# A change to a kernel

A Trainium2 kernel in raw Bass. Each change is traced through the code before it is run; then its result is given, and at the end why.

## The inputs

The reference program's inputs, by name, type and shape:

~~~text
x: float32 [16, 56, 256]
ctx_2048: float32 [16, 1500, 256]
L0_attn_w_qkv: float32 [768, 256]
L0_attn_w_out: float32 [256, 256]
L0_attn_w_c1: float32 [64, 256]
L0_attn_w_c2: float32 [1, 64]
L0_xattn_wq: float32 [256, 256]
L0_xattn_bq: float32 [256]
L0_xattn_wkv: float32 [512, 256]
L0_xattn_bkv: float32 [512]
L0_xattn_wp: float32 [256, 256]
L0_xattn_bp: float32 [256]
L0_ffn_gate_w: float32 [256, 8]
L0_ffn_gate_b: float32 [8]
L0_ffn_w1: float32 [8, 256, 1024]
L0_ffn_b1: float32 [8, 1024]
L0_ffn_w2: float32 [8, 1024, 256]
L0_ffn_b2: float32 [8, 256]
~~~

## The kernel

This version passes the check below. Parts that the changes do not touch are left out, as marked.

~~~python
from contextlib import ExitStack
import math
import numpy as np
import concourse.bass as bass
from concourse import mybir
ALU = mybir.AluOpType
ACT = mybir.ActivationFunctionType
AX = mybir.AxisListType
F32 = mybir.dt.float32
F32R = mybir.dt.float32r
BF16 = mybir.dt.bfloat16
F16 = mybir.dt.float16
U32 = mybir.dt.uint32
I32 = mybir.dt.int32
B, S, D = 16, 56, 256
M = 1500
H, DH = 16, 16
E, F = 8, 1024
P = 128
CH = D // P
SP = 64
TILES = B * SP // P
# ... lines 23 to 26 left out
PAIRS = H // 2
QW = 2 * S
VW = DH + 1
CHUNKS, MC = 3, 500
# ... lines 31 to 33 left out
FT = F // P
A_STEPS = 15
GT = 2 * B * S // P + E - 1
REGION = B * S // P
XT = E * REGION + GT - 2 * B * S // P
DUMP = XT * P
ROUTE = 14
EARLY = 5
XW = D + 4
# ... lines 43 to 45 left out
W_UP = 32.0
# ... lines 47 to 49 left out
BANK_O = 5
BANK_KV = 6
XG_BANK, H_BANK = 0, 1
Y_BANKS = (6, 5)
BANK_A = 7
W_BANKS = ((BANK_S + 1, BANK_S + 2), (BANK_T, BANK_T + 1))
def decoder_layer(nc, x_tok, x_T, ctx_T, w_qkv_T, w_out_T, wq, bq_row, w_kv_T, bk_col, bv_row, wp, bp_row,
                  gate_w, gate_b_row, w1, b1, w2, b2, rope_cos, rope_sin, head_mask, pair_mask, causal, ident, iota_row, sel,
                  before, valid, dump, iota_tiles, out):
    with ExitStack() as ctx:
        def sb(name, shape, dt=F32):
            return ctx.enter_context(nc.sbuf_tensor(name, shape, dt))[:]
        def sem(name):
            return ctx.enter_context(nc.semaphore(name))
        ps = ctx.enter_context(nc.psum_tensor("ps", [P, 8, 512], F32))
        id32 = sb("id32", [P, P])
# ... lines 66 to 73 left out
        before16 = sb("before16", [P, P], BF16)
        ones16 = sb("ones16", [P, P], BF16)
# ... lines 76 to 85 left out
        e_tab = sb("e_tab", [P, GT], I32)
# ... lines 87 to 101 left out
        zeros = sb("zeros", [P, XW])
# ... lines 103 to 118 left out
        g_den = sb("g_den", [P, 4])
        g_rec = sb("g_rec", [P, 4])
        g_gate = sb("g_gate", [P, 4])
        g_spare = sb("g_spare", [P, 4])
        g_token = sb("g_token", [P, 4], U32)
        whole = sb
        attention = ExitStack()
        def sb(name, shape, dt=F32):
            return attention.enter_context(nc.sbuf_tensor(name, shape, dt))[:]
# ... lines 128 to 140 left out
        a_x = sb("a_x", [P, D])
        a_xT = sb("a_xT", [P, CH, P])
# ... lines 143 to 155 stand in the diff
        v_sb = sb("v_sb", [P, 2, M // MT, H, VW])
        cos_sb = sb("cos_sb", [P, DH])
# ... lines 158 to 165 left out
        id_f16 = sb("id_f16", [P, QW], F16)
        nm_row = sb("nm_row", [P, KA + 1], F16)
# ... lines 168 to 210 left out
        w_am = sm[:, 0:CH, 0:2]
        w_s = sm[:, CH:2 * CH, 0:2]
# ... lines 213 to 234 stand in the diff
        dec_in = sem("dec_in")
        small_in = sem("small_in")
# ... lines 237 to 326 left out
        p_dve = sem("p_dve")
        p_pe = sem("p_pe")
# ... lines 329 to 343 stand in the diff
        y_lo_done = sem("y_lo_done")
        row_kept = sem("row_kept")
# ... lines 346 to 348 left out
        spare_zeroed = sem("spare_zeroed")
        scattered = sem("scattered")
        scattered_last = sem("scattered_last")
# ... lines 352 to 358 stand in the diff
        tx_done = sem("tx_done")
        xgT_done = sem("xgT_done")
        m1_done = sem("m1_done")
        b1_out = sem("b1_out")
        gelu_done = sem("gelu_done")
        m2_done = sem("m2_done")
        y_ready = sem("y_ready")
# ... lines 366 to 370 left out
        f_rstd = sem("f_rstd")
        f_out = [sem(f"f_out{q}") for q in range(TILES // 2)]
# ... lines 373 to 378 stand in the diff
        FOR_KV = [(wkv_raw, w_kv_T), (bk_sb[:], bk_col), (bv_b[:], bv_row)]
        FOR_DEC = [(wqkv_sb[:], w_qkv_T), (cos_sb[:], rope_cos), (sin_sb[:], rope_sin), (id32[:], ident),
# ... lines 381 to 386 left out
        W_GRID, W_INT, W_SCALED = (2, 10), (6, 17), 17
        UNIT = ((0, 0), (0, 2), (0, 1), (0, 3), (1, 2), (1, 0), (2, 0), (1, 3), (1, 1), (2, 2), (2, 3), (2, 1))
# ... lines 389 to 394 stand in the diff
            return ps[:, H_BANK + t // 2, D * (t % 2):D * (t % 2) + D]
        def key_place(par, c, g):
            return g if g == 1 else 2 * ((par + c) % 2)
# ... lines 398 to 413 left out
        at = {}
        @block.vector
        def _(dve):
            V = nc.vector
            dve.wait_ge(kv_in, 16 * len(FOR_KV))
            V.tensor_scalar(bk_sb[:], bk_sb[:], W_UP, None, ALU.mult).then_inc(bk_scaled, 1)
            V.tensor_scalar(wkv_hi[:], wkv_raw, W_UP, None, ALU.mult).then_inc(set_dve, 1)
            dve.wait_ge(set_dve, 1)
            V.scalar_tensor_tensor(wkv_lo[:], wkv_raw, W_UP, wkv_hi[:], ALU.mult, ALU.subtract).then_inc(set_dve, 1)
            def weights_grid(n):
# ... lines 424 to 431 left out
                V.tensor_tensor(w_t[n], w_nat[n], rs.unsqueeze(2).to_broadcast(shape), ALU.mult).then_inc(set_dve, 1)
            def weights_int8(n):
# ... lines 434 to 437 left out
                V.tensor_scalar(w_int[n], w_t[n], ROUND + 127.0, ROUND, ALU.min, ALU.subtract).then_inc(set_dve, 1)
                for c in range(CH):
                    V.tensor_scalar(w_diag[n][:, c], id32[:], w_s[:, c, n:n + 1], None, ALU.mult).then_inc(set_dve, 1)
# ... lines 441 to 446 left out
            def unit_step(b, par, u):
                c, g = UNIT[u]
                if g in KEYS:
# ... lines 450 to 452 left out
                    V.scalar_tensor_tensor(k_two[:, i, 1], ps[:, BANK_KV, 0:MC], bk_sb[:, g:g + 1], k_two[:, i, 0],
                                           ALU.add, ALU.subtract).then_inc(unit_out, 1)
# ... lines 455 to 573 left out
            def b_step(k, t):
# ... lines 575 to 661 left out
            def ends_of(counts):
                src = counts
                for i, step in enumerate((1, 2, 4)):
                    own(V.tensor_tensor(scan_e[:, i % 2, 4:], scan_e[:, src, 4:], scan_e[:, src, 4 - step:4 + E - step], ALU.add))
                    settle()
                    src = i % 2
# ... lines 668 to 696 left out
            def late_table():
                late = slice(EARLY, GT)
                few = slice(0, GT - EARLY)
                shape = [P, GT - EARLY, E]
                own(V.tensor_scalar(n_late[:], ps[:, BANK_A, E:2 * E], 1.0 / P, (P - 1.0) / P - 0.5 + 0.5 / P, ALU.mult, ALU.add))
                settle()
                own(V.tensor_scalar(n_late[:], n_late[:], ROUND, ROUND, ALU.add, ALU.subtract))
                settle()
                own(V.tensor_tensor(scan_e[:, 2, 4:], n_late[:], taken[:, 0:E], ALU.subtract))
                own(V.tensor_tensor(shift[:], taken[:, 1:E + 1], taken[:, 0:E], ALU.subtract))
                settle()
                own(V.tensor_tensor(n_late[:], shift[:], scan_e[:, 2, 4:], ALU.subtract))
                ends = ends_of(2)
                own(V.tensor_tensor(e_cmp[:], iota_t[:, few].unsqueeze(2).to_broadcast(shape),
                                    ends.unsqueeze(1).to_broadcast(shape), ALU.is_ge))
                settle()
                own(V.tensor_reduce(e_sum[:, late], e_cmp[:], AX.X, ALU.add))
                own(V.tensor_tensor(e_done[:], e_cmp[:], n_late[:].unsqueeze(1).to_broadcast(shape), ALU.mult))
                settle()
                own(V.tensor_scalar(e_tab[:, late], e_sum[:, late], E - 1.0, None, ALU.min))
                own(V.tensor_reduce(t_done[:, late], e_done[:], AX.X, ALU.add))
                own(V.scalar_tensor_tensor(t_row[:, late], e_sum[:, late], float(REGION), iota_t[:, few], ALU.mult, ALU.add))
                settle()
                own(V.scalar_tensor_tensor(r_tab[:, late], t_row[:, late], taken[:, 0:1], t_done[:, late], ALU.add, ALU.add))
                at["late tiles known"] = n[0]
# ... lines 722 to 767 left out
            V.tensor_tensor(ctx_lo[:, 0], ctx_raw[:, 0], ctx_hi[:, 0], ALU.subtract).then_inc(ctx_lo_done, 1)
# ... lines 769 to 793 left out
            V.tensor_scalar(base8[:], iota8[:], float(REGION * P), None, ALU.mult).then_inc(set_dve, 1)
# ... lines 795 to 806 left out
            for it in range(1, TILES - 1):
                batch(2 * it, 0, it, it + 1, True, it - 1)
                batch(2 * it + 1, 1, it, it + 1, True, it - 1)
            batch(B - 2, 0, TILES - 1, None, True, TILES - 2)
            batch(B - 1, 1, TILES - 1, None, False, TILES - 2)
            def xgT_step(g):
# ... lines 813 to 829 stand in the diff
                V.reciprocal(g_rec[:, one], g_den[:, one]).then_inc(gate_step, 1)
                dve.wait_ge(gate_step, 5 * g + 4)
                V.tensor_tensor(g_gate[:, one], g_num[:, one], g_rec[:, one], ALU.mult).then_inc(gate_step, 1)
            def y_step(g):
                q = g % 4
                e = dve.value_load(e_tab[0:1, g:g + 1], min_val=0, max_val=E - 1)
# ... lines 836 to 849 stand in the diff
            o_step(last)
            xgT_step(1)
# ... lines 852 to 887 stand in the diff
                                    ALU.add, ALU.is_equal).then_inc(hot_made, 1)
            def y_parts(k):
                g = GT - 2 + k
                dve.wait_ge(y_ready, g + 1)
                V.tensor_copy(y_hi[:, k], y_sb[:, g % 2]).then_inc(y_hi_done, 1)
                dve.wait_ge(y_hi_done, k + 1)
                V.tensor_tensor(y_lo[:, k], y_sb[:, g % 2], y_hi[:, k].bitcast(F32), ALU.subtract).then_inc(y_lo_done, 1)
# ... lines 895 to 907 stand in the diff
            h_lo_step(GT - 1, slice(4, FT), 1)
            y_step(GT - 2)
            y_parts(0)
            hot_step(1)
            y_step(GT - 1)
            y_parts(1)
            def normalise(q):
                dve.wait_ge(f_rstd, q + 1)
                for t in (2 * q, 2 * q + 1):
                    V.tensor_scalar(o_all[:, t], last_sum(t), mv8[:, t, 0:1], sm[:, 5, t:t + 1],
                                    ALU.subtract, ALU.mult).then_inc(f_out[q], 1)
            for q in range(TILES // 2):
                two = slice(2 * q, 2 * q + 2)
# ... lines 921 to 934 left out
        def _(sp):
            for dst, src in FOR_KV:
                sp.dma_start(dst, src[:]).then_inc(kv_in, 16)
            def load_x(t, first=False):
                if not first:
                    sp.wait_ge(a_y_done, t)
                sp.dma_start(a_x[:], x_tok[bass.ds(t, 1)].rearrange("a p n -> (a p) n")).then_inc(x_in, 16)
                sp.dma_start(a_xT[:], x_T[bass.ds(t, 1)].rearrange("a p c n -> (a p) c n")).then_inc(x_in, 16)
            def load_ctx(b, j, c, first=False):
                if not first:
                    sp.wait_ge(ctx_lo_done, CHUNKS * b + c - 1)
                sp.dma_start(ctx_raw[:, (CHUNKS * j + c) % 2], ctx_T[bass.ds(b, 1), c].rearrange("a p c n -> (a p) c n")).then_inc(ctx_in[(CHUNKS * j + c) % 2], 16)
# ... lines 947 to 957 left out
            for dst, src in FOR_DEC:
                sp.dma_start(dst, src[:]).then_inc(dec_in, 16)
            for n, src in enumerate((wq, wp)):
                sp.dma_start(w_nat[n], src[:]).then_inc(w_nat_in, 16)
            load_ctx(0, 0, 1, True)
            for dst, src in SMALL:
                sp.dma_start(dst, src[:]).then_inc(small_in, 16)
# ... lines 965 to 967 left out
            sp.dma_start(k_st[KS:KA].rearrange("p a r n -> p (a r) n")[:, 1:, 0:M],
                         k_st[KS:KA, 0, 0:1, 0:M].to_broadcast([KA - KS, 2 * PAIRS - 1, M])).then_inc(ones_in, 16)
# ... lines 970 to 979 left out
            def clear(rows, done, it, q):
                sp.dma_start(rows[bass.ds(it, 1), :, 2 * q:2 * q + 2].rearrange("a p e n -> (a p) e n"),
                             zeros[:].unsqueeze(1).to_broadcast([P, 2, XW])).then_inc(done, 16)
            def keep_x2(t, kept):
                sp.wait_ge(b_x2_kept, kept)
                sp.dma_start(sums_tiles[bass.ds(t, 1)].rearrange("a p n -> (a p) n"),
                             acc[:, bass.ds(t, 1)].rearrange("p a n -> p (a n)")).then_inc(sums_set, 16)
            def two_batches(it, first=False, last=False):
                for j in range(2):
                    b, b_next = 2 * it + 1 + j, 2 * it + 2 + j
                    for u in KEY_UNITS:
                        if u == 8 and j == 1 and not last:
                            load_x(it + 2)
                        keys(b, 1 - j, u)
                        if u == 0 and j == 0 and not first:
# ... lines 995 to 1000 stand in the diff
                            load_ctx(b_next, j, (0, 5, 8).index(u))
            two_batches(0, first=True)
# ... lines 1003 to 1030 stand in the diff
                    sp.wait_ge(row_read, g - 1)
                sp.dma_start(xg[:, g % 2], xs_tiles[rows].rearrange("a p n -> (a p) n")).then_inc(xg_in[g % 2], 16)
            sp.wait_ge(st_done, CHUNKS * PAIRS * (B - 1))
            sp.wait_ge(p_dve, at["early tiles known"])
# ... lines 1035 to 1041 left out
            sp.dma_start(b2_all[:], b2.unsqueeze(0).to_broadcast([P, E, D])).then_inc(b2_in, 16)
            for g in range(2, EARLY):
# ... lines 1044 to 1046 left out
            sp.dma_start(sums_tiles[TILES - 1], acc[:, TILES - 1]).then_inc(sums_last, 16)
            sp.wait_ge(p_dve, at["late tiles known"])
            sp.wait_ge(spare_zeroed, 16)
            sp.wait_ge(scattered_last, 16 * 2)
# ... lines 1051 to 1057 stand in the diff
            for q in range(TILES // 2):
                two = slice(2 * q, 2 * q + 2)
# ... lines 1060 to 1064 left out
        def _(pool):
# ... lines 1066 to 1068 left out
            nc.gpsimd.memset(ones16[:], 1.0).then_inc(set_pool, 1)
            nc.gpsimd.memset(zeros[:], 0.0).then_inc(set_pool, 1)
# ... lines 1071 to 1079 left out
            nc.gpsimd.memset(v_sb[:, 0, :, :, DH:VW], W_UP).then_inc(set_pool, 1)
# ... lines 1081 to 1091 left out
            def kbd_step(t, batches=(0, 1)):
                pool.wait_ge(a_qkT_done, t + 1)
                for g in range(CH):
                    for j in batches:
                        nc.gpsimd.tensor_tensor(
                            a_kbd[:, j, g],
                            a_qkT[:, CH + g, SP * j:SP * j + SP].unsqueeze(1).to_broadcast([P, HG, SP]),
                            hmask[:].unsqueeze(2).to_broadcast([P, HG, SP]), ALU.mult).then_inc(a_kbd_done, 1)
# ... lines 1100 to 1102 left out
            def b_rstd_step(t):
                pool.wait_ge(b_ln, 3 * t + 3)
                nc.gpsimd.tensor_tensor(b_rstd[:], b_ve[:], neg_half[:, 0:1], ALU.pow).then_inc(b_rstd_done, 1)
            def qbd_step(t, j, h, first=False):
                if j == 0:
                    pool.wait_ge(a_qlo_done, 2 * t + h + 1)
                if not first and h == 0:
                    pool.wait_ge(st_done, CHUNKS * PAIRS * (2 * t + j - 1))
                nc.gpsimd.tensor_tensor(
# ... lines 1112 to 1117 stand in the diff
            nc.gpsimd.tensor_copy(id_f16[:], id32[:, 0:QW]).then_inc(set_pool, 1)
            kbd_step(0, (1,))
            pool.wait_ge(small_in, 16 * len(SMALL))
            nc.gpsimd.tensor_copy(before16[:], before32).then_inc(set_pool, 1)
# ... lines 1122 to 1125 left out
            qbd_step(0, 0, 1, True)
            for h in range(2):
# ... lines 1128 to 1133 stand in the diff
                    scatter(it - 2)
                if it > 0:
# ... lines 1136 to 1147 stand in the diff
                for h in range(2):
                    qbd_step(it + 1, 1, h)
            def scatter(t):
                pool.wait_ge(tail_set, 5)
                pool.wait_ge(route, ROUTE * t + 3)
                nc.gpsimd.tensor_tensor(rows_all[:, t, D + 1:D + 2], euler[:], r_gap[:], ALU.pow).then_inc(p_pool, 1)
                pool.wait_ge(xs_zeroed, 16 * 4 * min(t + 1, REGION))
                pool.wait_ge(route, ROUTE * t + 13)
                pool.wait_ge(p_pool, t + 1)
                pool.wait_ge(b_x2_kept, t + 1)
                for k in range(2):
                    nc.gpsimd.indirect_dma_start(
                        out=xs, out_offset=bass.IndirectOffsetOnAxis(ap=slot_scatter[:, t, k:k + 1], axis=0),
                        in_=rows_all[:, t], in_offset=None).then_inc(scattered if t < TILES - 1 else scattered_last, 16)
# ... lines 1162 to 1172 stand in the diff
            ctx_lo_step(B - 1, 1, 1)
            scatter(TILES - 3)
# ... lines 1175 to 1185 stand in the diff
            for q in range(TILES // 2):
                two = slice(2 * q, 2 * q + 2)
# ... lines 1188 to 1190 left out
        def _(act):
            def copy(dst, src):
                return nc.scalar.copy(dst, src)
            def weights_step(n):
                act.wait_ge(set_pe, 2 * n + 2)
                copy((wqqT, wpqT)[n][:], ps[:, W_BANKS[n][0]].bitcast(BF16)[:, 0:CH * D].rearrange("p (c n) -> p c n", c=CH)).then_inc(set_act, 1)
                act.wait_ge(set_pe, 2 * n + 3)
                copy((swq_b, swp_b)[n][:], ps[:, W_BANKS[n][1], 0:D]).then_inc(set_act, 1)
# ... lines 1199 to 1218 left out
            def row_step(b, par, p):
                act.wait_ge(row_done, PAIRS * b + p + 1)
                copy(qbd[KS:KA, par, p].rearrange("p h s -> p (h s)"),
                     ps[KS:KA, BANK_T + CHUNKS * p % 2, TPC * QW:TPC * QW + S].bitcast(F16)).then_inc(row_out, 1)
            def exp_step(b, p, g):
                n = CHUNKS * p + g
                act.wait_ge(st_done, CHUNKS * PAIRS * b + n + 1)
                nc.scalar.activation(pT[0:MT, (PAIRS * b + p) % 3, TPC * g:TPC * g + TPC],
                                     ps[0:MT, BANK_T + n % 2, 0:TPC * QW].rearrange("p (t n) -> p t n", t=TPC),
                                     ACT.Exp, scale=1.0 / W_UP).then_inc(exp_done, 1)
            def oT_step(b, half):
                act.wait_ge(pv_done, PAIRS * b + 4 * half + 4)
                copy(oT_sb[:, b % 2, 4 * half:4 * half + 4], ps[:, BANK_O, 0:4 * QW].rearrange("p (c n) -> p c n", c=4)).then_inc(oT_done, 1)
            def a_step(k, t):
                if k == 1:
                    act.wait_ge(a_v_done, t + 1)
                    for j in range(2):
                        for hp in range(2):
                            src = ps[SP * j:SP * j + SP, BANK_A, 0:D].rearrange("p (r h d) -> p r h d", r=PAIRS, h=2)
                            copy(a_vb[SP * hp:SP * hp + SP, :, j, DH * hp:DH * hp + DH], src[:, :, hp]).then_inc(a_vb_done, 1)
                elif k == 2:
                    act.wait_ge(a_tqk_done, t + 1)
                    copy(a_qkT, ps[:, home(k, t)].rearrange("p (c n) -> p c n", c=4)).then_inc(a_qkT_done, 1)
# ... lines 1242 to 1244 left out
                elif k in (5, 6):
                    act.wait_ge(a_tp_done, 2 * t + k - 4)
                    copy(a_pT[:, 4 * (k - 5):4 * (k - 5) + 4], ps[:, home(k, t)].rearrange("p (c n) -> p c n", c=4)).then_inc(a_pT_done, 1)
                elif k == 8:
                    act.wait_ge(a_to_done, t + 1)
                    copy(a_oT, ps[:, BANK_A, 0:D].rearrange("p (c n) -> p c n", c=CH)).then_inc(a_oT_done, 1)
# ... lines 1251 to 1260 left out
            def b_step(k, t):
                if k == 1:
                    act.wait_ge(b_toq_done, t + 1)
                    copy(b_oqT, ps[:, BANK_A].bitcast(BF16)[:, 0:D].rearrange("p (c n) -> p c n", c=CH)).then_inc(b_oqT_done, 1)
                elif k == 4:
                    act.wait_ge(b_tx2_done, t + 1)
                    copy(b_x2T, ps[:, BANK_A, 0:D].rearrange("p (c n) -> p c n", c=CH)).then_inc(b_x2T_done, 1)
                    copy(acc[:, bass.ds(t, 1)].rearrange("p a n -> p (a n)"), b_x2).then_inc(b_x2_kept, 1)
# ... lines 1269 to 1321 left out
            copy(b1_col[:].rearrange("p e f -> p (e f)"), ps[:, W_BANKS[1][1], D:D + E * FT]).then_inc(b1_out, 1)
# ... lines 1323 to 1333 left out
            nc.scalar.activation(warm[:], b1_col[:, 0, 0:1], ACT.Gelu_apprx_tanh)
            def gelu_half(g, i):
                par = g % 2
                if i == 0:
                    act.wait_ge(p_dve, at["early tiles known"] if g < EARLY else at["late tiles known"])
                e = act.value_load(e_tab[0:1, g:g + 1], min_val=0, max_val=E - 1)
                if g >= 2:
                    act.wait_ge(m2_done, g - 1)
# ... lines 1342 to 1378 stand in the diff
                for t in (2 * q, 2 * q + 1):
                    nc.scalar.activation(o_all[:, t], last_sum(t), ACT.Identity, bias=sm[:, 6, t:t + 1]).then_inc(f_centre, 1)
                for t in (2 * q, 2 * q + 1):
                    act.wait_ge(f_centre, t + 1 - q)
                    nc.scalar.activation(o_all[:, t], o_all[:, t], ACT.Copy, scale=sm[:, 5, t:t + 1]).then_inc(f_out[q], 1)
        @block.tensor
        def _(pe):
            mm = nc.tensor.matmul
            def transpose(dst, src, n):
                return nc.tensor.transpose(dst, src, (id16 if src.dtype == BF16 else id32)[0:n, 0:n])
            def weights_step(n):
# ... lines 1390 to 1402 left out
                mm(ps[:, W_BANKS[n][1], 0:D], ones[:], w_diag[n].rearrange("p c n -> p (c n)"), start=True, stop=True).then_inc(set_pe, 1)
            SPLIT = ((0, 0), (0, 1), (1, 0))
# ... lines 1405 to 1570 left out
            def b_step(k, t, beside=False):
                A = ps[:, BANK_A]
                if k == 1:
                    if beside:
                        pe.wait_ge(a_masked, 2 * t + 6)
                    elif t == TILES - 1:
                        pe.wait_ge(p_dve, at["early tiles known"])
                    pe.wait_ge(b_oq_done, t + 1)
                    for c in range(CH):
                        last = transpose(A.bitcast(BF16)[:, P * c:P * c + P], b_oq[:, P * c:P * c + P], P)
                    last.then_inc(b_toq_done, 1)
                elif k == 2:
                    if beside:
                        pe.wait_ge(a_masked, 2 * t + 6)
                    pe.wait_ge(b_oqT_done, t + 1)
                    for c in range(CH):
                        last = mm(A[:, 0:D], b_oqT[:, c], wpqT[:, c], start=(c == 0), stop=(c == CH - 1))
                    last.then_inc(b_p_done, 1)
                elif k == 4:
                    if beside:
                        pe.wait_ge(a_oT_done, t + 3)
                    pe.wait_ge(b_x2_done, t + 1)
                    for c in range(CH):
                        last = transpose(A[:, P * c:P * c + P], b_x2[:, P * c:P * c + P], P)
                    last.then_inc(b_tx2_done, 1)
                elif k == 5:
                    if beside:
                        pe.wait_ge(a_y_done, t + 3)
                    pe.wait_ge(b_x2T_done, t + 1)
                    for c in range(CH):
                        last = mm(A[:, 0:E], b_x2T[:, c], gw_sb[:, c], start=(c == 0), stop=(c == CH - 1))
                    last.then_inc(b_gate_done, 1)
                elif k == 7:
                    if beside:
                        pe.wait_ge(a_q1_done, t + 3)
                    pe.wait_ge(route, ROUTE * t + 7)
                    last = mm(A[:, 0:E], before16[:], oh16[:], start=True, stop=(t == 0))
                    if t > 0:
                        last = mm(A[:, 0:E], ones16[:], ohsum[:], start=False, stop=True)
                    last.then_inc(p_pe, 1)
# ... lines 1611 to 1615 left out
            def batch(b, j, t_next, units_on, t_before):
                for slot in range(1, PAIRS + 1):
# ... lines 1618 to 1645 left out
                    else:
# ... lines 1647 to 1655 left out
                        if t_next is None and PAIRS * j + slot == 11:
                            mm(ps[:, BANK_KV, 0:E], ones16[:], oh16[:], start=True, stop=False)
                            mm(ps[:, BANK_KV, 0:E], ones16[:], ohsum[:], start=False, stop=True).then_inc(count_early, 1)
# ... lines 1659 to 1681 left out
            for it in range(1, TILES - 1):
                batch(2 * it, 0, it + 1, True, it - 1)
                batch(2 * it + 1, 1, it + 1, True, it - 1)
            batch(B - 2, 0, None, True, TILES - 2)
            batch(B - 1, 1, None, False, TILES - 2)
            def expert_of(g):
                return pe.value_load(e_tab[0:1, g:g + 1], min_val=0, max_val=E - 1)
            def tx(g):
                if g == 0:
# ... lines 1691 to 1743 stand in the diff
            for p in (PAIRS - 2, PAIRS - 1):
                pv(B - 1, 1, p)
# ... lines 1746 to 1788 stand in the diff
                    pe.wait_ge(y_lo_done, k + 1)
                    mm(last_sum(t), token_hot[:, k, t], y_hi[:, k], start=False, stop=False)
# ... lines 1791 to 1796 stand in the diff
            spread(0, 1)
# ... lines 1798 to 1803 left out
def dump_rows():
    row, tile, choice = np.ogrid[0:P, 0:TILES, 0:2]
    return np.where(row % SP < S, 0, DUMP + (choice * TILES + tile) * P + row).astype(np.float32)
# ... lines 1807 to 1855 left out
~~~

## The check

Each version is built for the chip and then run in the instruction-level simulator with its race detector on. The run must end, and the outputs must be finite and agree with the reference within bounds. A version can fail by a data race, a semaphore race, a deadlock, NaN or inf, wrong values, a read of memory that it has not written, or a refusal by the build. The simulator fills memory that was never written with NaN and refuses most reads of bytes that still belong to an earlier tile.

## Change 1, to the kernel above

~~~diff
--- before.py
+++ after.py
@@ -143,13 +143,11 @@
         a_xqT = sb("a_xqT", [P, CH, P], BF16)
         wkv_hi = sb("wkv_hi", [P, CH, 2 * D], F16)
         wkv_lo = sb("wkv_lo", [P, CH, 2 * D], F16)
-        sb("beside_wkv", [P, CH, D], F32)
-        sb("beside_wkv2", [P, CH, D], F32)
+        w_hl = sb("w_hl", [P, 2, F], F16)
         ctx_raw = sb("ctx_raw", [P, 2, CH, MC])
         ctx_hi = sb("ctx_hi", [P, 2, CH, MC], F16)
-        sb("beside_ctx", [P, CH, MC])
         ctx_lo = sb("ctx_lo", [P, 2, CH, MC], F16)
-        sb("beside_ctx2", [P, CH, MC])
+        w_raw = sb("w_raw", [P, 2, F])
         k_st = sb("k_st", [KA, 2, PAIRS, M + 4], F16)
         k_two = sb("k_two", [P, CH + 1, 2, MC], F16)
         q_st = sb("q_st", [KS, PAIRS, P], F16)
@@ -213,22 +211,23 @@
         w_rs = sm[:, 2 * CH:3 * CH, 0:2]
         attention.close()
         sb = whole
-        w2_sb = sb("w2_sb", [P, E, FT, D])
-        sb("to_keys", [P, 496])
-        w1_sb = sb("w1_sb", [P, 2, CH, F])
+        w2_sb = sb("w2_sb", [P, E, 2, 2 * F], F16)
+        sb("to_keys", [P, 544])
+        w1_sb = sb("w1_sb", [P, 2, CH, 2 * F], F16)
         xg = sb("xg", [P, 2, XW])
-        xgT = sb("xgT", [P, 2, CH, P])
+        xgT_hi = sb("xgT_hi", [P, 2, CH, P], F16)
+        xgT_lo = sb("xgT_lo", [P, 2, CH, P], F16)
         y_sb = sb("y_sb", [P, 2, D])
-        w2_hi = sb("w2_hi", [P, 2, FT, D], F32R)
-        h_hi = sb("h_hi", [P, 2, FT, P], F32R)
-        sb("to_values", [P, 248])
+        to_odd = sb("to_odd", [P, 376])
+        h_hi = sb("h_hi", [P, 2, FT, P], F16)
+        h_lo = sb("h_lo", [P, 2, FT, P], F16)
+        acc_odd = sb("acc_odd", [P, TILES, D])
+        sb("to_values", [P, 1920])
         b2_all = sb("b2_all", [P, E, D])
         hT = sb("hT", [P, 2, FT, P])
         g_b2 = sb("g_b2", [P, 4, D])
         token_row = sb("token_row", [P, P])
         token_hot = sb("token_hot", [P, 2, TILES, P], F32R)
-        w2_lo = sb("w2_lo", [P, 2, FT, D], F32R)
-        h_lo = sb("h_lo", [P, 2, FT, P], F32R)
         y_hi = sb("y_hi", [P, 2, D], F32R)
         y_lo = sb("y_lo", [P, 2, D], F32R)
         kv_in = sem("kv_in")
@@ -329,15 +328,16 @@
         p_pool = sem("p_pool")
         count_early = sem("count_early")
         w2_in = sem("w2_in")
-        w2_ahead = sem("w2_ahead")
         route = sem("route")
         w1_in = [sem(f"w1_in{i}") for i in range(2)]
         xs_zeroed = sem("xs_zeroed")
         sums_set = sem("sums_set")
         sums_last = sem("sums_last")
         row_made = sem("row_made")
-        w2_hi_done = sem("w2_hi_done")
-        w2_lo_done = sem("w2_lo_done")
+        raw_in = [sem(f"raw_in{k}") for k in range(2)]
+        w_parts_made = sem("w_parts_made")
+        w_parts_out = sem("w_parts_out")
+        odd_in = sem("odd_in")
         h_hi_done = sem("h_hi_done")
         h_lo_done = sem("h_lo_done")
         y_hi_done = sem("y_hi_done")
@@ -352,7 +352,7 @@
         xg_in = [sem(f"xg_in{i}") for i in range(2)]
         b1_in = sem("b1_in")
         b2_in = sem("b2_in")
-        added = sem("added")
+        added = [sem(f"added{k}") for k in range(2)]
         gate_step = sem("gate_step")
         gate_done = sem("gate_done")
         row_read = sem("row_read")
@@ -373,6 +373,10 @@
         k_dram = nc.dram_tensor("k_dram", (CH + 1, P, 2, MC), F16).ap()
         xs = nc.dram_tensor("xs", (DUMP + 2 * TILES * P, XW), F32).ap()
         sums = nc.dram_tensor("sums", ((TILES + 1) * P, D), F32).ap()
+        sums_odd = nc.dram_tensor("sums_odd", ((TILES + 1) * P, D), F32).ap()
+        w1_parts = nc.dram_tensor("w1_parts", (E, CH, P, 2 * F), F16).ap()
+        w2_parts = nc.dram_tensor("w2_parts", (E, 2, P, 2 * F), F16).ap()
+        odd_tiles = sums_odd.rearrange("(t p) n -> t p n", p=P)
         sums_tiles = sums.rearrange("(t p) n -> t p n", p=P)
         xs_tiles = xs[0:DUMP].rearrange("(g p) n -> g p n", p=P)
         xs_rows = xs[0:E * REGION * P].rearrange("(e i p) n -> i p e n", e=E, i=REGION)
@@ -389,6 +393,10 @@
         KEY_UNITS = [u for u in range(UNITS) if UNIT[u][1] in KEYS]
         C_FREE = (9 - UNITS, 0, 4)
         W2_AHEAD = (1, 2, 1, 1, 2, 1)
+        PIECES = [(2, e, i) for e in range(E // 2) for i in range(2)] + [(1, e, i) for e in range(E) for i in range(CH)] \
+            + [(2, e, i) for e in range(E // 2, E) for i in range(2)]
+        def adds_before(g):
+            return (g + 1) // 2 if g % 2 else g // 2
         def home(k, t):
             return BANK_S if t == 0 and k in (2, 4, 6) else BANK_A
         def last_sum(t):
@@ -813,17 +821,20 @@
                 dve.wait_ge(tx_done, g + 1)
                 if g < 2:
                     dve.wait_ge(st_done, CHUNKS * PAIRS * (B - 1))
-                V.tensor_copy(xgT[:, g % 2], ps[:, XG_BANK, 0:D].rearrange("p (c n) -> p c n", c=CH)).then_inc(xgT_done, 1)
+                src = ps[:, XG_BANK, 0:D].rearrange("p (c n) -> p c n", c=CH)
+                V.tensor_copy(xgT_hi[:, g % 2], src).then_inc(xgT_done, 1)
+                dve.wait_ge(xgT_done, 2 * g + 1)
+                V.tensor_tensor(xgT_lo[:, g % 2], src, xgT_hi[:, g % 2], ALU.subtract).then_inc(xgT_done, 1)
             def gate(g):
                 row, q = xg[:, g % 2], g % 4
                 one = slice(q, q + 1)
                 if g == EARLY:
                     dve.wait_ge(p_dve, at["late tiles known"])
-                if g > EARLY:
-                    dve.wait_ge(added, 16 * (g - 3))
+                if g >= 4:
+                    dve.wait_ge(added[g % 2], 16 * (g // 2 - 1))
                 V.scalar_tensor_tensor(g_num[:, one], row[:, D + 2:D + 3], e_sum[:, g:g + 1], row[:, D + 1:D + 2],
                                        ALU.is_equal, ALU.max).then_inc(gate_step, 1)
-                V.tensor_scalar(g_den[:, one], row[:, D + 1:D + 2], 1.0, None, ALU.add).then_inc(gate_step, 1)
+                V.tensor_scalar(g_den[:, one], row[:, D + 1:D + 2], 1.0, W_UP, ALU.add, ALU.mult).then_inc(gate_step, 1)
                 V.tensor_scalar(g_spare[:, one], row[:, D:D + 1], 0.5, p_back[:, 2:3], ALU.is_lt, ALU.mult).then_inc(gate_step, 1)
                 dve.wait_ge(gate_step, 5 * g + 3)
                 V.scalar_tensor_tensor(g_token[:, one], row[:, D:D + 1], -1.0, g_spare[:, one], ALU.add, ALU.max).then_inc(row_read, 1)
@@ -836,14 +847,17 @@
                 if g == 0:
                     dve.wait_ge(b2_in, 16)
                 dve.wait_ge(gate_step, 5 * g + 5)
-                V.tensor_scalar(g_b2[:, q], b2_all[:, bass.ds(e, 1)].rearrange("p a n -> p (a n)"), g_gate[:, q:q + 1], None,
-                                ALU.mult).then_inc(gate_done, 1)
+                V.tensor_scalar(g_b2[:, q], b2_all[:, bass.ds(e, 1)].rearrange("p a n -> p (a n)"), g_gate[:, q:q + 1], W_UP,
+                                ALU.mult, ALU.mult).then_inc(gate_done, 1)
                 dve.wait_ge(gate_done, g + 1)
                 dve.wait_ge(m2_done, g + 1)
                 if g > 1:
-                    dve.wait_ge(added, 16 * (g - 1))
+                    dve.wait_ge(added[g % 2], 16 * (g // 2))
                 V.scalar_tensor_tensor(y_sb[:, g % 2], ps[:, Y_BANKS[g % 2], 0:D], g_gate[:, q:q + 1], g_b2[:, q],
                                        ALU.mult, ALU.add).then_inc(y_ready, 1)
+            def h_lo_step(g, fs=slice(0, FT), half=0):
+                dve.wait_ge(h_hi_done, g + 1 + half)
+                V.tensor_tensor(h_lo[:, g % 2, fs], hT[:, g % 2, fs], h_hi[:, g % 2, fs], ALU.subtract).then_inc(h_lo_done, 1)
             last = TILES - 1
             xgT_step(0)
             gate(0)
@@ -852,36 +866,31 @@
             gate(1)
             b_tail(0, last)
             b_tail(1, last)
-            y_step(0)
+            h_lo_step(0)
             b_step(2, last)
             b_tail(2, last)
+            xgT_step(2)
             b_tail(3, last)
-            xgT_step(2)
             gate(2)
-            y_step(1)
+            h_lo_step(1)
+            y_step(0)
             b_step(5, last)
             b_step(6, last)
             dve.wait_ge(p_pe, TILES + 1)
             b_step(7, last)
             xgT_step(3)
+            h_lo_step(2)
+            late_table()
+            y_step(1)
             gate(3)
-            late_table()
-            y_step(2)
             xgT_step(4)
             gate(4)
-            y_step(3)
+            y_step(2)
+            h_lo_step(3)
             xgT_step(EARLY)
             gate(EARLY)
-            y_step(EARLY - 1)
-            def w2_lo_step(g):
-                e = dve.value_load(e_tab[0:1, g:g + 1], min_val=0, max_val=E - 1)
-                dve.wait_ge(w2_hi_done, g - EARLY + 1)
-                V.tensor_tensor(w2_lo[:, g % 2], w2_sb[:, bass.ds(e, 1)].rearrange("p a f n -> p (a f) n"),
-                                w2_hi[:, g % 2].bitcast(F32), ALU.subtract).then_inc(w2_lo_done, 1)
-            def h_lo_step(g, fs=slice(0, FT), half=0):
-                dve.wait_ge(h_hi_done, g - EARLY + 1 + half)
-                V.tensor_tensor(h_lo[:, g % 2, fs], hT[:, g % 2, fs], h_hi[:, g % 2, fs].bitcast(F32),
-                                ALU.subtract).then_inc(h_lo_done, 1)
+            y_step(3)
+            h_lo_step(EARLY - 1)
             def hot_step(k):
                 for t in range(TILES):
                     V.tensor_scalar(token_hot[:, k, t], token_row[:], float(P * t + 1), xg[:, (GT - 2 + k) % 2, D:D + 1],
@@ -895,13 +904,10 @@
             for g in range(EARLY, GT):
                 if g + 1 < GT:
                     xgT_step(g + 1)
-                w2_lo_step(g)
-                if g + 1 < GT:
                     gate(g + 1)
                 if g < GT - 1:
                     h_lo_step(g)
-                    if g > EARLY:
-                        y_step(g - 1)
+                    y_step(g - 1)
             dve.wait_ge(row_kept, 1)
             hot_step(0)
             h_lo_step(GT - 1, slice(0, 4), 0)
@@ -995,6 +1001,8 @@
                             sp.wait_ge(xs_zeroed, 16 * 4 * it)
                         if u in (0, 2, 8, 11) and j == 0:
                             clear(xs_rows, xs_zeroed, it, (0, 2, 8, 11).index(u))
+                        if u == 11 and j == 1:
+                            sp.dma_start(odd_tiles[bass.ds(it, 1)].rearrange("a p n -> (a p) n"), zeros[:, 0:D]).then_inc(sums_set, 16)
                         if u == 2 and j == 1 and not first:
                             keep_x2(it - 1, it)
                         if u in (0, 5, 8):
@@ -1003,28 +1011,31 @@
             with sp.Fori(1, TILES - 2) as it:
                 two_batches(it)
             two_batches(TILES - 2, last=True)
-            sp.dma_start(xs_tiles[E * REGION:].rearrange("g p n -> p g n"),
-                         zeros[:].unsqueeze(1).to_broadcast([P, XT - E * REGION, XW])).then_inc(spare_zeroed, 16)
-            sp.dma_start(sums_tiles[TILES], zeros[:, 0:D]).then_inc(sums_set, 16)
-            half = FT // 2
-            ahead = [(e, f) for e in range(E // 2) for f in (0, half)]
+            ahead = [(e, i) for e in range(E // 2) for i in range(2)]
             sp.wait_ge(a_qlo_done, 2 * TILES)
             sp.wait_ge(a_x1_kept, TILES)
             for u, pieces in zip(KEY_UNITS, W2_AHEAD):
                 keys(B - 1, 1, u)
-                for e, f in ahead[:pieces]:
-                    sp.dma_start(w2_sb[:, e, f:f + half], w2[e, :, f:f + half]).then_inc(w2_ahead, 16)
+                sp.wait_ge(w_parts_out, 16 * E)
+                for e, i in ahead[:pieces]:
+                    sp.dma_start(w2_sb[:, e, i], w2_parts[e, i]).then_inc(w2_in, 16)
                 ahead = ahead[pieces:]
             sp.wait_ge(unit_done, UNITS * B)
             sp.wait_ge(ctx_lo_done, CHUNKS * B)
+            sp.wait_ge(w_parts_out, 16 * len(PIECES))
             for e in range(E // 2, E):
-                sp.dma_start(w2_sb[:, e], w2[e]).then_inc(w2_in, 16)
+                sp.dma_start(w2_sb[:, e], w2_parts[e].rearrange("i p n -> p i n")).then_inc(w2_in, 16)
+            sp.dma_start(xs_tiles[E * REGION:].rearrange("g p n -> p g n"),
+                         zeros[:].unsqueeze(1).to_broadcast([P, XT - E * REGION, XW])).then_inc(spare_zeroed, 16)
+            sp.dma_start(sums_tiles[TILES], zeros[:, 0:D]).then_inc(sums_set, 16)
+            for t in (TILES - 1, TILES):
+                sp.dma_start(odd_tiles[t], zeros[:, 0:D]).then_inc(sums_set, 16)
             keep_x2(TILES - 2, TILES - 1)
             def load_w1(g):
                 e = sp.value_load(e_tab[0:1, g:g + 1], min_val=0, max_val=E - 1)
                 if g >= 2:
                     sp.wait_ge(m1_done, 2 * g - 2)
-                sp.dma_start(w1_sb[:, g % 2], w1[bass.ds(e, 1)].rearrange("a p c n -> (a p) c n")).then_inc(w1_in[g % 2], 16)
+                sp.dma_start(w1_sb[:, g % 2], w1_parts[bass.ds(e, 1)].rearrange("a c p n -> p (a c) n")).then_inc(w1_in[g % 2], 16)
             def load_xg(g):
                 rows = bass.ds(sp.value_load(r_tab[0:1, g:g + 1], min_val=0, max_val=XT - 1), 1)
                 if g >= 2:
@@ -1051,7 +1062,9 @@
             for g in range(EARLY, GT):
                 load_xg(g)
                 load_w1(g)
-            sp.wait_ge(added, 16 * (GT - 2))
+            sp.wait_ge(added[1], 16 * adds_before(GT - 2))
+            sp.dma_start(acc_odd[:], odd_tiles[0:TILES].rearrange("t p n -> p t n")).then_inc(odd_in, 16)
+            sp.wait_ge(added[0], 16 * (GT - 2 - adds_before(GT - 2)))
             for q in range(TILES // 2):
                 sp.dma_start(acc[:, 2 * q:2 * q + 2], sums_tiles[2 * q:2 * q + 2].rearrange("t p n -> p t n")).then_inc(sum_in[q], 16)
             out_rows = out.rearrange("(t j) p n -> j p t n", j=2)
@@ -1112,6 +1125,29 @@
                     qbd[0:KS, j, 4 * h:4 * h + 4],
                     q_st[:, 4 * h:4 * h + 4, SP * j:SP * j + S].unsqueeze(2).to_broadcast([KS, 4, 2, S]),
                     pmask[:].unsqueeze(1).unsqueeze(3).to_broadcast([KS, 4, 2, S]), ALU.mult).then_inc(qbd_done, 1)
+            def load_piece(n):
+                of, e, i = PIECES[n]
+                src = w1[e, :, i] if of == 1 else w2[e, :, 4 * i:4 * i + 4].rearrange("p f n -> p (f n)")
+                nc.gpsimd.dma_start(w_raw[:, n % 2], src).then_inc(raw_in[n % 2], 16)
+            def split_piece(n):
+                of, e, i = PIECES[n]
+                pool.wait_ge(raw_in[n % 2], 16 * (n // 2 + 1))
+                if n > 0:
+                    pool.wait_ge(w_parts_out, 16 * n)
+                raw = w_raw[:, n % 2]
+                nc.gpsimd.tensor_scalar(raw, raw, W_UP, None, ALU.mult).then_inc(w_parts_made, 1)
+                pool.wait_ge(w_parts_made, 3 * n + 1)
+                nc.gpsimd.tensor_copy(w_hl[:, 0], raw).then_inc(w_parts_made, 1)
+                pool.wait_ge(w_parts_made, 3 * n + 2)
+                nc.gpsimd.tensor_tensor(w_hl[:, 1], raw, w_hl[:, 0], ALU.subtract).then_inc(w_parts_made, 1)
+                pool.wait_ge(w_parts_made, 3 * n + 3)
+                nc.gpsimd.dma_start((w1_parts if of == 1 else w2_parts)[e, i],
+                                    w_hl[:].rearrange("p i n -> p (i n)")).then_inc(w_parts_out, 16)
+                if n + 2 < len(PIECES):
+                    load_piece(n + 2)
+            def split_pieces(it, first, last):
+                for n in range(5 * it + first, min(5 * it + last, len(PIECES))):
+                    split_piece(n)
             ctx_lo_step(0, 0, 1, True)
             pool.wait_ge(dec_in, 16 * len(FOR_DEC))
             nc.gpsimd.tensor_copy(id16[:], id32[:]).then_inc(set_pool, 1)
@@ -1128,6 +1164,8 @@
                 qbd_step(0, 1, h, True)
             pool.wait_ge(set_pe, 5)
             nc.gpsimd.memset(v_sb[:, 1, :, :, DH:VW], W_UP).then_inc(ones_v, 1)
+            load_piece(0)
+            load_piece(1)
             def iteration(it, t_before):
                 ctx_lo_step(2 * it + 1, 1, 1)
                 if it > 1:
@@ -1136,12 +1174,15 @@
                     pool.wait_ge(b_oq_done, it)
                 kbd_step(it + 1)
                 ctx_lo_step(2 * it + 1, 1, 2)
+                split_pieces(it, 0, 2)
                 ctx_lo_step(2 * it + 2, 0, 0)
                 if t_before is not None:
                     b_rstd_step(t_before)
                 ctx_lo_step(2 * it + 2, 0, 1)
+                split_pieces(it, 2, 3)
                 rstd_step(it + 1)
                 ctx_lo_step(2 * it + 2, 0, 2)
+                split_pieces(it, 3, 5)
                 qbd_step(it + 1, 0, 0)
                 ctx_lo_step(2 * it + 3, 1, 0)
                 qbd_step(it + 1, 0, 1)
@@ -1162,11 +1203,11 @@
             def add(g):
                 pool.wait_ge(row_read, g + 1)
                 pool.wait_ge(y_ready, g + 1)
-                if g > 0:
-                    pool.wait_ge(added, 16 * g)
+                if g > 1:
+                    pool.wait_ge(added[g % 2], 16 * (g // 2))
                 nc.gpsimd.indirect_dma_start(
-                    out=sums, out_offset=bass.IndirectOffsetOnAxis(ap=g_token[:, g % 4:g % 4 + 1], axis=0),
-                    in_=y_sb[:, g % 2], in_offset=None, compute_op=ALU.add).then_inc(added, 16)
+                    out=sums_odd if g % 2 else sums, out_offset=bass.IndirectOffsetOnAxis(ap=g_token[:, g % 4:g % 4 + 1], axis=0),
+                    in_=y_sb[:, g % 2], in_offset=None, compute_op=ALU.add).then_inc(added[g % 2], 16)
             iteration(0, None)
             for it in range(1, TILES - 1):
                 iteration(it, it - 1)
@@ -1175,11 +1216,11 @@
             ctx_lo_step(B - 1, 1, 2)
             b_rstd_step(TILES - 2)
             scatter(TILES - 2)
-            pool.wait_ge(sums_set, 16 * TILES)
+            b_rstd_step(TILES - 1)
+            pool.wait_ge(sums_set, 16 * (2 * TILES + 1))
             add(0)
-            b_rstd_step(TILES - 1)
+            scatter(TILES - 1)
             add(1)
-            scatter(TILES - 1)
             pool.wait_ge(sums_last, 16)
             for g in range(2, GT - 2):
                 add(g)
@@ -1342,37 +1383,28 @@
                 act.wait_ge(m1_done, 2 * g + i + 1)
                 for q in range(4):
                     last = nc.scalar.activation(hT[:, par, 4 * i + q], ps[:, H_BANK + 2 * par + i, P * q:P * q + P],
-                                                ACT.Gelu_apprx_tanh,
+                                                ACT.Gelu_apprx_tanh, scale=1.0 / W_UP,
                                                 bias=b1_col[:, bass.ds(e, 1), 4 * i + q:4 * i + q + 1].rearrange("p a n -> p (a n)"))
                 last.then_inc(gelu_done, 1)
-            gelu_half(0, 0)
-            gelu_half(0, 1)
-            b_step(1, TILES - 1)
-            gelu_half(1, 0)
-            gelu_half(1, 1)
-            b_step(4, TILES - 1)
-            def w2_hi_step(g):
-                act.wait_ge(p_dve, at["late tiles known"])
-                e = act.value_load(e_tab[0:1, g:g + 1], min_val=0, max_val=E - 1)
-                act.wait_ge(m2_done, g - 1)
-                copy(w2_hi[:, g % 2], w2_sb[:, bass.ds(e, 1)].rearrange("p a f n -> p (a f) n")).then_inc(w2_hi_done, 1)
             def h_hi_step(g, fs=slice(0, FT), half=1):
                 act.wait_ge(gelu_done, 2 * g + 1 + half)
                 copy(h_hi[:, g % 2, fs], hT[:, g % 2, fs]).then_inc(h_hi_done, 1)
-            for g in range(2, GT):
-                if g >= EARLY:
-                    w2_hi_step(g)
+            for g in range(GT):
                 if g == EARLY:
                     act.wait_ge(row_made, 1)
-                    copy(token_row[:], ps[:, BANK_O, 0:P]).then_inc(row_kept, 1)
+                    copy(token_row[:], ps[:, XG_BANK, D:D + P]).then_inc(row_kept, 1)
                 gelu_half(g, 0)
                 if g == GT - 1:
                     h_hi_step(g, slice(0, 4), 0)
                 gelu_half(g, 1)
                 if g == GT - 1:
                     h_hi_step(g, slice(4, FT), 1)
-                elif g >= EARLY:
+                else:
                     h_hi_step(g)
+                if g == 0:
+                    b_step(1, TILES - 1)
+                elif g == 1:
+                    b_step(4, TILES - 1)
             for q in (0, 2):
                 act.wait_ge(f_mean, q // 2 + 1)
                 act.wait_ge(f_rstd, q + 1)
@@ -1691,53 +1723,50 @@
                     pe.wait_ge(max_done, PAIRS * B)
                 pe.wait_ge(xg_in[g % 2], 16 * (g // 2 + 1))
                 if g > 0:
-                    pe.wait_ge(xgT_done, g)
+                    pe.wait_ge(xgT_done, 2 * g)
                 for c in range(CH):
                     last = transpose(ps[:, XG_BANK, P * c:P * c + P], xg[:, g % 2, P * c:P * c + P], P)
                 last.then_inc(tx_done, 1)
             def m1_half(g, i):
                 par = g % 2
                 pe.wait_ge(w1_in[par], 16 * (g // 2 + 1))
-                pe.wait_ge(xgT_done, g + 1)
+                pe.wait_ge(xgT_done, 2 * g + 2)
                 if g >= 2:
                     pe.wait_ge(gelu_done, 2 * g - 3 + i)
                 for q in range(4):
                     f = 4 * i + q
-                    for c in range(CH):
-                        last = mm(ps[:, H_BANK + 2 * par + i, P * q:P * q + P],
-                                  w1_sb[:, par, c, P * f:P * f + P], xgT[:, par, c],
-                                  start=(c == 0), stop=(c == CH - 1))
+                    for n, (x, w) in enumerate(SPLIT):
+                        for c in range(CH):
+                            last = mm(ps[:, H_BANK + 2 * par + i, P * q:P * q + P],
+                                      w1_sb[:, par, c, F * w + P * f:F * w + P * f + P], (xgT_hi, xgT_lo)[x][:, par, c],
+                                      start=(n == 0 and c == 0), stop=(n == 2 and c == CH - 1))
                 last.then_inc(m1_done, 1)
             def m1(g):
                 m1_half(g, 0)
                 m1_half(g, 1)
             def m2(g):
+                par = g % 2
                 if g == 0:
-                    pe.wait_ge(w2_ahead, 16 * E)
-                    pe.wait_ge(w2_in, 16 * (E - E // 2))
+                    pe.wait_ge(w2_in, 16 * (E + E // 2))
                 elif g == 1:
                     pe.wait_ge(o_read, TILES)
                 e = expert_of(g)
                 if g >= 2:
                     pe.wait_ge(y_ready, g - 1)
-                for f in range(FT):
-                    if f % 4 == 0:
-                        pe.wait_ge(gelu_done, 2 * g + f // 4 + 1)
-                    last = mm(ps[:, Y_BANKS[g % 2], 0:D], hT[:, g % 2, f],
-                              w2_sb[:, bass.ds(e, 1), f].rearrange("p a n -> p (a n)"), start=(f == 0), stop=(f == FT - 1))
-                last.then_inc(m2_done, 1)
-            def m2_split(g):
-                par = g % 2
-                pe.wait_ge(y_ready, g - 1)
-                pe.wait_ge(w2_lo_done, g - EARLY + 1)
-                pe.wait_ge(h_lo_done, g - EARLY + 1)
+                pe.wait_ge(h_lo_done, g + 1)
                 for f in range(FT):
                     if g == GT - 1 and f == 4:
-                        pe.wait_ge(h_lo_done, g - EARLY + 2)
-                    for i, (x, w) in enumerate(SPLIT):
-                        last = mm(ps[:, Y_BANKS[par], 0:D], (h_hi, h_lo)[x][:, par, f], (w2_hi, w2_lo)[w][:, par, f],
-                                  start=(f == 0 and i == 0), stop=(f == FT - 1 and i == 2))
+                        pe.wait_ge(h_lo_done, g + 2)
+                    for n, (x, w) in enumerate(SPLIT):
+                        a = F * w + D * (f % 4)
+                        last = mm(ps[:, Y_BANKS[par], 0:D], (h_hi, h_lo)[x][:, par, f],
+                                  w2_sb[:, bass.ds(e, 1), f // 4, a:a + D].rearrange("p a n -> p (a n)"),
+                                  start=(f == 0 and n == 0), stop=(f == FT - 1 and n == 2))
                 last.then_inc(m2_done, 1)
+            def carried_odd(q):
+                pe.wait_ge(odd_in, 16)
+                mm(ps[:, H_BANK + q].rearrange("p (t n) -> p t n", t=2), id32[:], acc_odd[:, 2 * q:2 * q + 2],
+                   start=True, stop=False)
             last_tile = TILES - 1
             pe.wait_ge(p_dve, at["early tiles known"])
             tx(0)
@@ -1746,43 +1775,42 @@
             o_back(last_tile)
             m1(0)
             tx(1)
+            m1_half(1, 0)
+            b_step(1, last_tile)
+            m1_half(1, 1)
+            b_step(2, last_tile)
             m2(0)
-            b_step(1, last_tile)
-            m1_half(1, 0)
-            b_step(2, last_tile)
-            m1_half(1, 1)
             tx(2)
+            m1_half(2, 0)
+            b_step(4, last_tile)
+            m1_half(2, 1)
+            b_step(5, last_tile)
             m2(1)
-            b_step(4, last_tile)
-            m1_half(2, 0)
-            b_step(5, last_tile)
-            m1_half(2, 1)
             b_step(7, last_tile)
             mm(ps[:, BANK_A, E:2 * E], ones16[:], oh16[:], start=True, stop=False)
             mm(ps[:, BANK_A, E:2 * E], ones16[:], ohsum[:], start=False, stop=True).then_inc(p_pe, 1)
+            mm(ps[:, XG_BANK, D:D + P], ones16[:], before16[:], start=True, stop=True).then_inc(row_made, 1)
             tx(3)
+            m1(3)
             m2(2)
-            m1(3)
             tx(4)
+            m1(4)
             m2(3)
-            m1(4)
             pe.wait_ge(p_dve, at["late tiles known"])
             tx(EARLY)
-            m2(EARLY - 1)
-            pe.wait_ge(y_ready, EARLY - 1)
-            mm(ps[:, BANK_O, 0:P], ones16[:], before16[:], start=True, stop=True).then_inc(row_made, 1)
             for g in range(EARLY, GT):
                 m1_half(g, 0)
                 if g + 1 < GT:
                     tx(g + 1)
                 m1_half(g, 1)
-                if g > EARLY:
-                    m2_split(g - 1)
-            m2_split(GT - 1)
+                m2(g - 1)
+            for q in (2, 3):
+                carried_odd(q)
+            m2(GT - 1)
             def carried(q):
                 pe.wait_ge(sum_in[q], 16)
                 mm(ps[:, H_BANK + q].rearrange("p (t n) -> p t n", t=2), id32[:], acc[:, 2 * q:2 * q + 2],
-                   start=True, stop=False)
+                   start=False, stop=False)
             def spread(q, k):
                 for t in (2 * q, 2 * q + 1):
                     pe.wait_ge(hot_made, TILES * k + t + 1)
@@ -1791,6 +1819,8 @@
                     last = mm(last_sum(t), token_hot[:, k, t], y_lo[:, k], start=False, stop=(k == 1 and t % 2 == 1))
                     if k == 1:
                         last.then_inc(hot_done, 1)
+            carried_odd(0)
+            carried_odd(1)
             carried(0)
             spread(0, 0)
             carried(1)
~~~

### Trace

1. Diff in order.
 - Tiles: the spacers become `w_hl` and `w_raw`. `w2_sb` and `w1_sb` become F16 halves. `xgT` splits into hi and lo, `acc_odd` is new, and `w2_hi`/`w2_lo` go.
 - Semaphores: `w2_ahead`, `w2_hi_done` and `w2_lo_done` go. `raw_in`, `w_parts_made`, `w_parts_out` and `odd_in` are new, and `added` becomes a list of two.
 - DRAM: `sums_odd`, `w1_parts` and `w2_parts`; also `PIECES` and `adds_before`.
 - DVE: split `xgT`, W_UP in the gate, earlier `h_lo_step`, reordered tail.
 - SP: clears of `odd_tiles`, loads from the parts, waits on `added[0]` and `added[1]`.
 - Pool: `load_piece`, `split_piece`, `add` alternating targets.
 - ACT: gelu scale, `h_hi_step` for every g, `token_row` from XG_BANK.
 - PE: three-term `m1` and `m2`, `carried_odd`, reordered tail.

2. Space. `w_hl` is 2*1024*2 = 4096 bytes, equal to the two removed 2048-byte spacers. `w_raw` is 8192 against 8000. In the second layout `w2_sb` stays 65536 and `w1_sb` 16384. `to_keys` grows 192 bytes, and the old run `w2_hi`+`h_hi`+`to_values` of 16384+8192+992 = 25568 equals 1504+4096+4096+8192+7680 = 25568. The later `w2_lo` and `h_lo` go. Growth is 192 bytes; the total needs left-out lines.

3. Pieces. `PIECES` has 8+16+8 = 32. TILES = 16*64/128 = 8, so `iteration` runs for it = 0..6. At it = 0 n is 0..4; at it = 3, 15..19; at it = 6, `min(5 * it + last, len(PIECES))` stops it at 30 and 31. All 32 are written. Can `w_hl` be overwritten while its DMA reads it? `pool.wait_ge(w_parts_out, 16 * n)` closes that for n > 0. Can `load_piece(n + 2)` overwrite `w_raw` too soon? It follows the wait for `w_parts_made` at 3n+3, after all readers of that slot.

4. Who writes the parts before SP reads them? The first 8 pieces are w2 for e = 0..3, and SP waits `16 * E` = 128, exactly eight ordered increments. The later loads, `load_w1` among them, follow `16 * len(PIECES)` on the same queue. `w2_in` receives 8+4 = 12 increments, and `m2(0)` waits `16 * (E + E // 2)` = 16*12. These agree.

5. `sums_set`: `keep_x2` gives 6 in the loops and 1 after; the odd clears give 7 (it = 0..6) and 2 more; `sums_tiles[TILES]` gives 1. The total is 17, and the Pool waits `16 * (2 * TILES + 1)` = 16*17. Every row of `sums_odd` is cleared before `add(1)`.

6. Scaling. `w1` and `w2` are raised by 32. The gelu takes `scale=1.0 / W_UP`. `g_den` is (1+x)*32, so `g_gate` is divided by 32, and `g_b2` multiplies back by W_UP. The results are consistent. The subtraction reading `src` has one PSUM input, which the Trainium skill's PSUM page permits on VectorE.

7. Tail order. `m1_half(1, 0)` needs `xgT_done` 4, from `xgT_step(1)`. `m2(0)` needs `h_lo_done` 1, whose chain is gelu(0), `h_hi_step(0)`, `h_lo_step(0)`; none of these needs `m2(0)`. `m2(2)` now follows `m1(3)`, and DVE issues `xgT_step(3)` before `y_step(2)`. No cycle appears there.

8. `token_row` now comes from `ps[:, XG_BANK, D:D + P]`. The matmul follows `m1_half(2, 0)`, whose `xgT_done` 6 covers DVE's reads of bank 0. The ACT copy at g = 5 waits only for `row_made`. Does anything order it against `tx(5)` writing columns 0..255 of bank 0, or `xgT_step(5)` reading them? `tx(g)` waits `xg_in` and `xgT_done`; no printed wait mentions `row_kept` on the PE. The bytes are disjoint, but the skill's PSUM page says two engines on one bank and quadrant at once collide. A bank conflict is thus possible, depending on timing.

9. `added` by count. GT = 1792/128 + 8 - 1 = 21. The Pool runs `add(0)`, `add(1)` and `for g in range(2, GT - 2)`, that is 2..18. Odd g are 1,3,...,17: nine. Even g are 0,2,...,18: ten. DVE's waits: `y_step(2)` asks `added[0]` 16; `y_step(11)` asks `added[1]` 16*5, from 1,3,5,7,9; `y_step(19)` asks 16*9 = 144, all nine odd adds; `y_step(20)` asks `added[0]` 160. All can be met. `gate(4)` asks 16*(2-1) = 16, which `add(0)` meets.

10. SP at the end: `sp.wait_ge(added[1], 16 * adds_before(GT - 2))`. GT - 2 = 19 is odd, so `return (g + 1) // 2 if g % 2 else g // 2` gives 20//2 = 10. The wait is for 160, while `added[1]` ends at 144. Could another increment supply the missing 16? Only `add` increments `added`; the last two tiles, 19 and 20, go through `y_parts` and `spread`, and the printed Pool code passes from the add loop to the closing `for q` loop. None comes. The function counts even tiles while the semaphore holds odd ones.

11. Followed on: SP never issues `acc_odd`, so `odd_in` stays 0. `carried_odd(2)` on the PE stops at `pe.wait_ge(odd_in, 16)`, before `m2(GT - 1)`. DVE's `y_step(20)` waits for `m2_done` 21 and stops as well. The `sum_in` loads and the output never follow. The second wait, 16*(19-10) = 144 on `added[0]`, would be one add short of the ten, a race or wrong sums, but it is not reached.

12. `carried_odd(2)` opens banks 3 and 4 with `start=True`, last used by g = 19. `m2(GT - 2)` before it waits `h_lo_done`, which follows the gelu of 19. The order holds.

13. Weighing: the wait of step 10 cannot be met on any schedule and stops SP, PE and DVE. The bank overlap of step 8 is possible only by timing, though it would come earlier. The forecast is a hang, with a bank conflict as the alternative.

Verdict before the run: it deadlocks (chance of passing: 3 in 100).

### Result

The version failed with a data race.

~~~text
PsumBankConflict: PSUM bank conflict (core 0): PE WRITE(ps) and the earlier Activation READ(ps) both use PSUM bank 0, partitions 0-31, and nothing orders them: the earlier instruction is Activation instruction #918 and engine PE is only synchronized with Activation instructions through #908.
Prior Instruction I-7313 : ACT TensorCopy wait:S[row_made]>=1 out=[dt.float32@token_row_set:[[128, 128], [1, 128]]] in=[dt.float32@ps_set+256:[[4096, 128], [1, 128]]]  update:S[row_kept]++1
Current Instruction I-18887 :  PE Matmult wait:S[xgT_done]>=10 out=[dt.float32@ps_set:[[4096, 128], [1, 128]]] in=[dt.float32@id32_set:[[128, 128], [1, 128]], dt.float32@xg_set+260:[[520, 128], [1, 128]]] start_tensor_calc=True stop_tensor_calc=True is_transpose=True tile_size=(128, 128) tile_position=(0, 0) 
~~~

## Trying a fix

Step 8 found this: the prior ACT copy is `token_row` from bank 0, waiting `row_made`; the current PE transpose, waiting `xgT_done` 10, is `tx(5)`. `tx(EARLY)` needs `row_kept`. Step 10's miscount is mended too: `adds_before` must count odd tiles, nine before 19.

~~~diff
--- before.py
+++ after.py
@@ -397,5 +397,5 @@
             + [(2, e, i) for e in range(E // 2, E) for i in range(2)]
         def adds_before(g):
-            return (g + 1) // 2 if g % 2 else g // 2
+            return g // 2
         def home(k, t):
             return BANK_S if t == 0 and k in (2, 4, 6) else BANK_A
@@ -1798,4 +1798,5 @@
             m2(3)
             pe.wait_ge(p_dve, at["late tiles known"])
+            pe.wait_ge(row_kept, 1)
             tx(EARLY)
             for g in range(EARLY, GT):
~~~

The new wait puts `tx(5)`, and so `xgT_step(5)`, after the ACT copy. That copy follows tile 4's gelu, which needs only `m1(4)` and `m2(2)`, both issued earlier on the PE, so no cycle forms. SP now waits for 144 on `added[1]` and 160 on `added[0]`, the nine odd and ten even adds. The remaining risk is a later fault in the closing banks, the space total or the left-out lines. Chance of passing: 84 in 100.

The patched version passed the check.

The run confirms that the two hunks together close the bank conflict and let the closing waits be met; neither was tested alone, and nothing ran on a chip. The patch cures both faults. "needs only `m1(4)` and `m2(2)`" is false: `gelu_half` also waits for `p_dve` at "early tiles known", already reached there. Given up is any overlap of `tx(5)` with tile 4's gelu, `h_hi_step(4)` and the copy.

## Why change 1 failed

The Trainium skill's PSUM page gives the rule: two engines must not use one bank and quadrant at once, disjoint columns included. The first kernel kept the row in `BANK_O`, Y bank 5. Its next writer there, `m2_split(EARLY)`, waited for `h_lo_done`, behind an ACT `h_hi_step` queued after the copy.

For the second fault: a wait for more than a semaphore's increments add up to never ends.

On a chip. By the PSUM page a chip would be harmed whenever the two overlap: `PSUM_COLLISION`, and likely wrong `token_row` values. Not run.

The trace in hindsight. Step 8 found the exact pair: "The ACT copy at g = 5 waits only for `row_made`", against `tx(5)` in bank 0. It then called the conflict possible "depending on timing", and step 13 "possible only by timing". The check looks at what semaphores order, not at how a schedule happens to fall.

Following the PE's waits would have settled it: `m2(3)` reaches `h_hi_step(3)`, the PE then waits for `p_dve` at "late tiles known", and `tx(5)` adds the load's `xg_in` and DVE's `xgT_done`. None of these is behind the copy, and the copy lies behind `h_hi_step(4)`. No semaphore orders the pair on any schedule, and `tx(EARLY)` comes well before the PE's wait for `odd_in`. Step 13 itself noted that the overlap "would come earlier", yet ranked the hang first.

The hang of step 10 is sound by count: `added[1]` ends at 144 against a wait for 160. The failing run stopped before it, so it was never seen. The patched version waits for 144 there and for 160 on `added[0]`.

Step 12 has a small slip: `carried_odd(2)` opens only bank 3, since it writes `ps[:, H_BANK + q]`, and `carried_odd(3)` opens bank 4. Its conclusion on the order is not affected.

To carry over. When a change moves a PSUM result into a bank and quadrant that is used again later, trace the waits of the next access by an engine other than the reader's back to the reader's completion, even for disjoint columns. If none leads there, and nothing orders the reader behind that access either, the missing order is itself the fault, and it ranks ahead of a hang later in the program.
